# A change to a kernel

A Trainium2 kernel in Tile for eight cores. Each change is traced through the code before it is run; then its result is given, and at the end why.

## The inputs

From the reference program:

~~~python
kernel_name = 'mk_recurrent_d1_jaxref_r8_c8ed87'
~~~

The reference program's inputs, by name, type and shape, before any split over the cores:

~~~text
L0_attn_x: bfloat16 [1, 1024, 512]
L0_attn_wq: bfloat16 [512, 512]
L0_attn_bq: bfloat16 [512]
L0_attn_wk: bfloat16 [512, 128]
L0_attn_bk: bfloat16 [128]
L0_attn_wv: bfloat16 [512, 128]
L0_attn_bv: bfloat16 [128]
L0_ffn_W: bfloat16 [512, 512]
L0_ffn_b: bfloat16 [512]
L0_ffn_A: bfloat16 [8, 512, 16]
L0_ffn_B: bfloat16 [8, 16, 512]
L0_ffn_p_scores: bfloat16 [8]
~~~

## The kernel

This version passes the check below.

~~~python
import contextlib
import numpy as np
import concourse.bass as bass
from concourse import mybir
from concourse.replica_groups import get_cc_xor_peer_info
F32, BF, FH = mybir.dt.float32, mybir.dt.bfloat16, mybir.dt.float16
ALU = mybir.AluOpType
ACTF = mybir.ActivationFunctionType
ET = mybir.EngineType
SHIFT = 45.0
def input_shard_spec():
    return {}
def rope_tables():
    inv = 1.0 / 10000.0 ** (np.arange(0, 16, 2, dtype=np.float32) / 16)
    ang = np.arange(1024, dtype=np.float32)[None, :] * inv[:, None]
    c8, s8 = np.cos(ang), np.sin(ang)
    cs = np.concatenate([c8, c8, -s8, s8]).astype(np.float16)
    return np.tile(cs, (4, 2)), np.ascontiguousarray(cs.T)
def kernel(tc, ins, outs):
    nc = tc.nc
    ins = {k: v[tuple([slice(None)] * len(v.shape))] for k, v in ins.items()}
    x = ins["L0_attn_x"][0]
    out = outs[0][0]
    wq, bq, wk, bk, wv, bv = (ins["L0_attn_" + n] for n in ("wq", "bq", "wk", "bk", "wv", "bv"))
    W, b, A, Bm, ps = (ins["L0_ffn_" + n] for n in ("W", "b", "A", "B", "p_scores"))
    ktab_np, qtab_np = rope_tables()
    ktab_d = nc.inline_tensor(ktab_np, name="ktab")
    qtab_d = nc.inline_tensor(qtab_np, name="qtab")
    id_d = nc.inline_tensor(np.eye(128, dtype=np.float16), name="idh")
    with contextlib.ExitStack() as es:
        cst = es.enter_context(tc.sbuf_pool(name="cst", bufs=1))
        wrk = es.enter_context(tc.sbuf_pool(name="wrk", bufs=3))
        pp = es.enter_context(tc.sbuf_pool(name="pp", bufs=5))
        psS = es.enter_context(tc.psum_pool(name="psS", bufs=2))
        psA = es.enter_context(tc.psum_pool(name="psA", bufs=1))
        psW = es.enter_context(tc.psum_pool(name="psW", bufs=2))
        es.enter_context(tc.manual_schedule(engines={ET.PE, ET.Activation, ET.DVE, ET.Pool, ET.SP}))
        def sb(shape, dt, name):
            return cst.tile(shape, dt, name=name)
        xs = [sb([128, 512], BF, f"x{j}") for j in range(8)]
        ktab = sb([128, 1024], FH, "ktab_s")
        qtab = sb([128, 32], FH, "qtab_s")
        idh = sb([128, 128], FH, "idh_s")
        wk_r = sb([128, 4, 128], BF, "wk_r")
        wv_r = sb([128, 4, 128], BF, "wv_r")
        wq_r = sb([128, 4, 512], BF, "wq_r")
        bqb = sb([1, 512], BF, "bqb")
        bfb = sb([128, 512], BF, "bfb")
        bkr = sb([1, 128], BF, "bkr")
        bvb = sb([128, 128], BF, "bvb")
        WT = sb([128, 4, 512], BF, "WT")
        A_r = sb([128, 4, 8, 16], BF, "A_r")
        B_r = sb([128, 512], BF, "B_r")
        p_c = sb([128, 1], BF, "p_c")
        wq_v = wq.rearrange("(c p) n -> p c n", p=128)
        def arms():
            for arm in tc.SwitchCoreId([ET.SP], n=128):
                rank = arm.logical % 8
                def lx(j):
                    g = (rank + j) % 8
                    nc.sync.dma_start(out=xs[j][:], in_=x[g * 128:(g + 1) * 128, :])
                yield rank * 128, lx
        nc.scalar.preload_act_table_set("natural_log_exp_and_others")
        for o, lx in arms():
            lx(0)
            lx(1)
        nc.scalar.dma_start(out=idh[:], in_=id_d[:, :])
        nc.scalar.dma_start(out=wk_r[:], in_=wk.rearrange("(c p) n -> p c n", p=128))
        for o, lx in arms():
            nc.sync.dma_start(out=qtab[:], in_=qtab_d[o:o + 128, :])
            nc.sync.dma_start(out=ktab[:, 0:128], in_=ktab_d[:, o:o + 128])
        nc.scalar.dma_start(out=wq_r[:, :, 0:256], in_=wq_v[:, :, 0:256])
        nc.scalar.dma_start(out=wq_r[:, :, 256:512], in_=wq_v[:, :, 256:512])
        tc.no_sync_barrier()
        for o, lx in arms():
            lx(2)
            lx(3)
            nc.sync.dma_start(out=wv_r[:], in_=wv.rearrange("(c p) n -> p c n", p=128))
            nc.sync.dma_start(out=ktab[:, 128:1024], in_=ktab_d[:, o + 128:o + 1024])
        nc.sync.dma_start_transpose(out=WT[:], in_=W)
        for o, lx in arms():
            for j in range(4, 8):
                lx(j)
        nc.sync.dma_start(out=bfb[:], in_=b.unsqueeze(0).broadcast_to([128, 512]))
        for c in range(4):
            nc.sync.dma_start(out=A_r[:, c], in_=A[:, c * 128:(c + 1) * 128, :].rearrange("e p r -> p e r"))
        nc.sync.dma_start(out=B_r[:], in_=Bm.rearrange("e r o -> (e r) o"))
        nc.sync.dma_start(out=p_c[:], in_=ps.unsqueeze(1).broadcast_to([8, 16]).unsqueeze(2))
        nc.sync.dma_start(out=bvb[:], in_=bv.unsqueeze(0).broadcast_to([128, 128]))
        warm = sb([128, 512], BF, "warm")
        nc.gpsimd.memset(warm[:], 0.0)
        ones = sb([1, 128], FH, "ones")
        nc.gpsimd.memset(ones[:], 1.0)
        nc.gpsimd.dma_start(out=bqb[:], in_=bq.unsqueeze(0))
        nc.gpsimd.dma_start(out=bkr[:], in_=bk.unsqueeze(0))
        vaug = sb([128, 8, 8, 32], BF, "vaug")
        nc.gpsimd.memset(vaug[:, :, :, 16:32], 0.0)
        nc.gpsimd.memset(vaug[:, :, :, 16:17], 1.0)
        bkx = sb([1, 2, 4, 2, 16], BF, "bkx")
        dst, src = bkx[:].rearrange("p f j u d -> p (f j) u d"), bkr[:].rearrange("p (g d) -> p g d", d=16)
        nc.gpsimd.tensor_copy(out=dst[:, :, 0, :], in_=src)
        for h in range(2):
            nc.gpsimd.tensor_copy(out=dst[:, :, 1, h * 8:h * 8 + 8], in_=src[:, :, 8 - h * 8:16 - h * 8])
        Sb, Pb = {}, {}
        for i in range(2):
            Sb[i] = psS.tile([128, 2, 512], F32, name="S")
        def dummy(n, cols=512):
            for i in range(n):
                nc.tensor.matmul(Sb[1][:, 1, 0:cols], lhsT=warm[:, 0:128], rhs=warm[:, 0:cols], start=True, stop=True)
        def dummy2(n):
            d = psW.tile([128, 512], F32, name="dmy", tag="w")
            for i in range(n):
                nc.tensor.matmul(d[:], lhsT=warm[:, 0:128], rhs=warm[:], start=True, stop=True)
        dummy(8)
        wkx = sb([128, 4, 2, 4, 2, 16], BF, "wkx")
        def expand(eng, dst, src):
            eng(out=dst[:, :, 0, :], in_=src)
            for h in range(2):
                eng(out=dst[:, :, 1, h * 8:h * 8 + 8], in_=src[:, :, 8 - h * 8:16 - h * 8])
        def act_copy(out, in_):
            nc.scalar.activation(out=out, in_=in_, func=ACTF.Copy)
        khat = sb([128, 2, 1024], FH, "khat")
        xnT = [sb([128, 4, 128], FH, f"xnT{j}") for j in range(8)]
        xn = [sb([128, 512], FH, f"xn{j}") for j in range(8)]
        mv = sb([128, 8, 2], F32, "mv")
        lv = sb([128, 1], F32, "lv")
        rs = sb([128, 8], F32, "rs")
        nb = sb([128, 1], F32, "nb")
        epsb = sb([128, 1], F32, "epsb")
        shb = sb([128, 1], F32, "shb")
        nc.vector.memset(epsb[:], 1e-5)
        half = sb([128, 3], F32, "half")
        nc.vector.memset(half[:, 0:1], -0.5)
        nc.vector.memset(half[:, 1:3], 0.5)
        nc.vector.memset(shb[:], -SHIFT)
        def stats(j):
            st = wrk.tile([128, 6], F32, name="st")
            nc.vector.bn_stats(out=st[:], in_=xs[j][:])
            nc.vector.bn_aggr(out=mv[:, j], in_=st[:])
        def rstd0():
            nc.scalar.activation(out=lv[:], in_=mv[:, 0, 1:2], func=ACTF.Ln, bias=epsb[:])
            nc.scalar.activation(out=rs[:, 0:1], in_=lv[:], func=ACTF.Exp, scale=-0.5)
        sts = {}
        def bn1(j):
            sts[j] = wrk.tile([128, 6], F32, name="st")
            nc.vector.bn_stats(out=sts[j][:], in_=xs[j][:])
        def LNs(j):
            bn1(j)
            bn2(j)
        def bn2(j):
            nc.vector.bn_aggr(out=mv[:, j], in_=sts[j][:])
            nc.gpsimd.tensor_scalar(out=mv[:, j, 1:2], in0=mv[:, j, 1:2], scalar1=1e-5, scalar2=None, op0=ALU.add)
            nc.gpsimd.tensor_tensor(out=rs[:, j:j + 1], in0=mv[:, j, 1:2], in1=half[:, 0:1], op=ALU.pow)
        def norm(j):
            nc.vector.tensor_scalar(out=xn[j][:], in0=xs[j][:], scalar1=mv[:, j, 0:1], scalar2=rs[:, j:j + 1],
                                    op0=ALU.subtract, op1=ALU.mult)
        def norm_act(j):
            nc.gpsimd.tensor_scalar(out=nb[:], in0=mv[:, j, 0:1], scalar1=rs[:, j:j + 1], scalar2=-1.0,
                                    op0=ALU.mult, op1=ALU.mult)
            nc.scalar.activation(out=xn[j][:], in_=xs[j][:], func=ACTF.Identity, scale=rs[:, j:j + 1], bias=nb[:])
        def TD(j):
            nc.sync.dma_start_transpose(out=xnT[j][:], in_=xn[j][:])
        def T(j, act=False):
            tp = psW.tile([128, 4, 128], FH, name="tp", tag="w")
            for c in range(4):
                nc.tensor.transpose(tp[:, c, :], xn[j][:, c * 128:(c + 1) * 128], idh[:])
            (act_copy if act else nc.vector.tensor_copy)(out=xnT[j][:], in_=tp[:])
        def Kmm(j, kp, halves=(0, 1)):
            for f in halves:
                for c in range(4):
                    nc.tensor.matmul(kp[:, f, :], lhsT=wkx[:, c, f].rearrange("p j u d -> p (j u d)"),
                                     rhs=xnT[j][:, c, :], start=c == 0, stop=c == 3)
        def Kev(j, kp, halves=(0, 1)):
            for f in halves:
                nc.vector.scalar_tensor_tensor(out=khat[:, f, j * 128:(j + 1) * 128], in0=kp[:, f], scalar=bkc[:, f:f + 1],
                                               in1=ktab[:, j * 128:(j + 1) * 128], op0=ALU.add, op1=ALU.mult)
        def K(j, f):
            kp = psW.tile([128, 2, 128], F32, name="kp", tag="w")
            Kmm(j, kp, (f,))
            Kev(j, kp, (f,))
        def V(j, act=False, vp=None):
            if vp is None:
                vp = psW.tile([128, 128], F32, name="vp", tag="w")
            for c in range(4):
                nc.tensor.matmul(vp[:], lhsT=xnT[j][:, c, :], rhs=wv_r[:, c, :], start=c == 0, stop=c == 3)
            (act_copy if act else nc.vector.tensor_copy)(out=vaug[:, j, :, 0:16],
                                                         in_=vp[:].rearrange("p (g d) -> p g d", d=16))
        qz = sb([128, 2, 2, 4, 128], FH, "qz")
        mask = sb([128, 2], F32, "mask")
        nc.vector.memset(mask[:], 0.0)
        for g in range(4):
            nc.vector.memset(mask[32 * g:32 * g + 32, g % 2:g % 2 + 1], 1.0)
        qr = sb([128, 2, 4, 4, 2, 2, 8], FH, "qr")
        def qbias(f, qp):
            nc.tensor.matmul(qp[f][:], lhsT=ones[:], rhs=bqb[:, f * 256:(f + 1) * 256],
                             start=True, stop=False)
        def qmm(f, qp):
            for c in range(4):
                nc.tensor.matmul(qp[f][:], lhsT=xnT[0][:, c, :], rhs=wq_r[:, c, f * 256:(f + 1) * 256],
                                 start=False, stop=c == 3)
        def qrope(f, qp):
            qv = qp[f][:].rearrange("p (h d) -> p h d", d=16)
            t1 = wrk.tile([128, 4, 4, 16], FH, name="t1")
            t2 = wrk.tile([128, 4, 4, 16], FH, name="t2")
            cosb = qtab[:, 0:16].unsqueeze(1).broadcast_to([128, 16, 16])
            nc.vector.tensor_tensor(out=t1[:].rearrange("p j r d -> p (j r) d"), in0=qv, in1=cosb, op=ALU.mult)
            t2v = t2[:].rearrange("p j r d -> p (j r) d")
            for h in range(2):
                sinb = qtab[:, 16 + h * 8:24 + h * 8].unsqueeze(1).broadcast_to([128, 16, 8])
                nc.vector.tensor_tensor(out=t2v[:, :, h * 8:h * 8 + 8], in0=qv[:, :, 8 - h * 8:16 - h * 8], in1=sinb, op=ALU.mult)
            return t1, t2
        def qadd(f, t1, t2):
            o = qr[:, f].rearrange("p r j u h e -> p r j u (h e)")
            for u in range(2):
                nc.vector.tensor_tensor(out=o[:, :, :, u], in0=t1[:].rearrange("p j r d -> p r j d"),
                                        in1=t2[:].rearrange("p j r d -> p r j d"), op=ALU.add)
        qts = {}
        def qT(f, pool, tag):
            qt = qts[f] = pool.tile([128, 4, 128], FH, name=f"qt{f}", tag=tag)
            for r in range(4):
                nc.tensor.transpose(qt[:, r, :], qr[:, f, r].rearrange("p j u h e -> p (j u h e)"), idh[:])
        def qTc(f):
            for jj in range(2):
                nc.vector.tensor_scalar(out=qz[:, f, jj], in0=qts[f][:], scalar1=mask[:, jj:jj + 1], scalar2=None, op0=ALU.mult)
        order = [(0, 0), (1, 0), (0, 1), (1, 1)] + [(j, f) for j in range(2, 6) for f in range(2)] + [(6, 0), (7, 0)]
        units = [(j, f, jj) for j, f in order for jj in range(2)] + [(j, 1, jj) for jj in range(2) for j in (6, 7)]
        acc = {}
        def QK(i):
            j, f, jj = units[i]
            if i > 1:
                Sb[i] = psS.tile([128, 2, 512], F32, name="S")
            S = Sb[i]
            for u in range(2):
                nc.tensor.matmul(S[:, u, :], lhsT=khat[64 * u:64 * u + 64, f, j * 128:(j + 1) * 128],
                                 rhs=qz[64 * u:64 * u + 64, f, jj].rearrange("p r q -> p (r q)"),
                                 start=True, stop=True, tile_position=(64 * u, 0))
        def EXP(i):
            P = Pb[i] = pp.tile([128, 2, 512], BF, name="P")
            nc.scalar.activation(out=P[:], in_=Sb[i][:], func=ACTF.Exp, scale=0.25, bias=-SHIFT)
        npv = [0, 0]
        def PV(i):
            j, f, jj = units[i]
            if f not in acc:
                acc[f] = psA.tile([128, 4, 4, 32], F32, name=f"acc{f}", tag=f"a{f}")
            for u in range(2):
                for r in range(4):
                    k = npv[f]
                    o = Tl[:, u, r, :] if i >= 30 else acc[f][:, jj + 2 * u, r, 0:17]
                    nc.tensor.matmul(o, lhsT=Pb[i][:, u, r * 128:(r + 1) * 128], rhs=vaug[:, j, f * 4 + jj + 2 * u, 0:17],
                                     start=k == 0 or (f == 1 and k == 112), stop=k == 127 or (f == 1 and k == 111))
                    npv[f] += 1
        g_t = sb([128, 512], F32, "g_t")
        xg = sb([128, 512], F32, "xg")
        z = sb([128, 512], F32, "z")
        m = sb([128, 512], F32, "m")
        uT = sb([128, 128], FH, "uT")
        def zmm(k):
            sl = slice(k * 128, (k + 1) * 128)
            for c in range(4):
                nc.tensor.matmul(zt[:, sl], lhsT=xnT[0][:, c, :], rhs=WT[:, c, sl], start=c == 0, stop=c == 3)
        def zev():
            nc.vector.tensor_tensor(out=z[:], in0=zt[:], in1=bfb[:], op=ALU.add)
        def ffu():
            up = psW.tile([128, 128], F32, name="up", tag="w")
            for c in range(4):
                nc.tensor.matmul(up[:], lhsT=A_r[:, c].rearrange("p e r -> p (e r)"), rhs=xnT[0][:, c, :],
                                 start=c == 0, stop=c == 3)
            nc.vector.tensor_scalar(out=uT[:], in0=up[:], scalar1=p_c[:], scalar2=None, op0=ALU.mult)
        def ffm():
            mp = psW.tile([128, 512], F32, name="mp", tag="w")
            nc.tensor.matmul(mp[:], lhsT=uT[:], rhs=B_r[:], start=True, stop=True)
            nc.vector.tensor_copy(out=m[:], in_=mp[:])
        fs = {}
        n2 = sb([128, 2], F32, "n2")
        nr = sb([128, 2], F32, "nr")
        def ffsq(src, col, k):
            junk = wrk.tile([128, 512], F32, name="junk")
            nc.vector.scalar_tensor_tensor(out=junk[:], in0=src[:], scalar=k, in1=src[:], op0=ALU.mult, op1=ALU.mult,
                                           accum_out=n2[:, col:col + 1])
        def ffn2():
            nc.gpsimd.tensor_tensor(out=nr[:], in0=n2[:], in1=half[:, 1:3], op=ALU.pow)
        def ffn3():
            gm = sb([128, 1], F32, "gm")
            nc.vector.tensor_scalar(out=gm[:], in0=nr[:, 1:2], scalar1=1e-6, scalar2=None, op0=ALU.add)
            nc.vector.reciprocal(out=gm[:], in_=gm[:])
            nc.vector.tensor_scalar(out=gm[:], in0=gm[:], scalar1=nr[:, 0:1], scalar2=1.0, op0=ALU.mult, op1=ALU.min)
            h = fs["h"] = sb([128, 512], F32, "h")
            nc.vector.scalar_tensor_tensor(out=h[:], in0=m[:], scalar=gm[:], in1=z[:], op0=ALU.mult, op1=ALU.add)
        def ffn4():
            e = fs["e"] = sb([128, 512], F32, "e")
            nc.scalar.activation(out=e[:], in_=fs["h"][:], func=ACTF.Exp, scale=-1.0)
        def ffn5(q):
            e, h = fs["e"], fs["h"]
            sl = slice(q * 128, (q + 1) * 128)
            nc.vector.tensor_scalar(out=e[:, sl], in0=e[:, sl], scalar1=1.0, scalar2=None, op0=ALU.add)
            nc.vector.reciprocal(out=e[:, sl], in_=e[:, sl])
            nc.gpsimd.tensor_tensor(out=g_t[:, sl], in0=h[:, sl], in1=e[:, sl], op=ALU.mult)
            gv = g_t[:, sl].rearrange("p (g r d) -> p g r d", r=4, d=16)
            bb = bvb[:, q * 32:(q + 1) * 32].rearrange("p (g d) -> p g d", d=16).unsqueeze(2).broadcast_to([128, 2, 4, 16])
            xv = xg[:, sl].rearrange("p (g r d) -> p g r d", r=4, d=16)
            nc.gpsimd.tensor_tensor(out=xv, in0=gv, in1=bb, op=ALU.mult)
            nc.gpsimd.tensor_tensor(out=xg[:, sl], in0=xg[:, sl], in1=xs[0][:, sl], op=ALU.add)
        ob = [sb([128, 256], BF, f"ob{f}") for f in range(2)]
        rcv = [sb([128, 7, 256], BF, f"rcv{f}") for f in range(2)]
        def accv(f, jj):
            v = acc[f][:].rearrange("q (u j) r e -> q u j r e", j=2)
            return v[:, :, jj]
        def piece31(Tl):
            S = sb([128, 2, 4, 17], F32, "S31")
            nc.vector.tensor_tensor(out=S[:], in0=Tl[:], in1=TS[:], op=ALU.add)
            piece(1, 1, S[:])
        def piece(f, jj=None, src=None):
            n = 4 if jj is None else 2
            if src is None:
                src = acc[f][:] if jj is None else accv(f, jj)
            def cols(t):
                t = t[:, f * 256:(f + 1) * 256] if t.shape[1] == 512 else t
                if jj is None:
                    return t.rearrange("q (g c) -> q g c", g=4)
                return t.rearrange("q (u j c) -> q u j c", u=2, j=2)[:, :, jj]
            rc = wrk.tile([128, n, 4], F32, name=f"rc{n}")
            nc.vector.reciprocal(out=rc[:].unsqueeze(3), in_=src[:, :, :, 16:17])
            s = wrk.tile([128, n, 4, 16], F32, name=f"s{n}")
            s2 = s[:].rearrange("q j r d -> q j (r d)")
            nc.vector.tensor_tensor(out=s[:], in0=src[:, :, :, 0:16],
                                    in1=cols(g_t[:]).rearrange("q j (r d) -> q j r d", r=4), op=ALU.mult)
            nc.vector.tensor_tensor(out=s[:], in0=s[:], in1=rc[:].unsqueeze(3).broadcast_to([128, n, 4, 16]), op=ALU.mult)
            nc.vector.tensor_tensor(out=cols(ob[f][:]), in0=s2, in1=cols(xg[:]), op=ALU.add)
        def gather(f, tcc):
            for arm in tc.SwitchCoreId([ET.Pool], n=128):
                rank = arm.logical % 8
                if rank == 0:
                    tcc.wait_entry_barrier(synchronizes=[rcv[f][:]])
                    n = 0
                    for r in range(1, 8):
                        n += get_cc_xor_peer_info(arm.logical - rank + r, r).peer_dma_mask.bit_count()
                    tcc.wait_inc(tcc.sems[f], n, acquire=[rcv[f][:]])
                else:
                    p = get_cc_xor_peer_info(arm.logical, rank)
                    tcc.remote_dma(rcv[f][:, rank - 1, :], ob[f][:], remote_sem=tcc.sems[f], pid=p.peer_pid,
                                   routing_id=p.peer_routing_id, dma_engine_mask=p.peer_dma_mask)
            for arm in tc.SwitchCoreId([ET.SP], n=128):
                if arm.logical % 8 == 0:
                    nc.sync.dma_start(out=out[0:128, f * 256:(f + 1) * 256], in_=ob[f][:])
                    nc.sync.dma_start(out=out[128:1024, f * 256:(f + 1) * 256].rearrange("(s p) c -> p s c", p=128),
                                      in_=rcv[f][:])
        qp = [psA.tile([128, 256], F32, name=f"qp{f}", tag=f"a{f}") for f in range(2)]
        stats(0)
        rstd0()
        norm(0)
        expand(act_copy, wkx[:].rearrange("p c f j u d -> p (c f j) u d"), wk_r[:].rearrange("p c (g d) -> p (c g) d", d=16))
        LNs(1)
        T(0)
        norm_act(1)
        qbias(0, qp)
        qmm(0, qp)
        kp0 = Sb[0][:, 1, 0:256].rearrange("p (f n) -> p f n", f=2)
        Kmm(0, kp0)
        t0 = qrope(0, qp)
        qadd(0, *t0)
        bkp = Sb[0][:, 0, 0:2]
        for f in range(2):
            nc.tensor.matmul(bkp[:, f:f + 1], lhsT=bkx[:, f].rearrange("p j u d -> p (j u d)"), rhs=ones[:, 0:1],
                             start=True, stop=True)
        bkc = sb([128, 2], F32, "bkc")
        act_copy(bkc[:], bkp)
        qbias(1, qp)
        qmm(1, qp)
        T(1, act=True)
        qT(0, psA, "a0")
        V(0, act=True, vp=Sb[1][:, 0, 0:128])
        Kev(0, kp0)
        qTc(0)
        QK(0)
        QK(1)
        kp1 = psW.tile([128, 2, 128], F32, name="kp", tag="w")
        Kmm(1, kp1)
        dm = psA.tile([128, 512], F32, name="dm", tag="a0")
        def fill(n):
            for i in range(n):
                nc.tensor.matmul(dm[:], lhsT=warm[:, 0:128], rhs=warm[:], start=True, stop=True)
        EXP(0)
        t1 = qrope(1, qp)
        qadd(1, *t1)
        Kev(1, kp1, (0,))
        fill(1)
        QK(2)
        qT(1, psW, "w")
        EXP(1)
        Kev(1, kp1, (1,))
        qTc(1)
        V(1)
        LNs(2)
        QK(3)
        zt = psA.tile([128, 512], F32, name="zt", tag="a1")
        zmm(0)
        zmm(1)
        LNs(3)
        norm(2)
        pieces = {}
        def at(i, *fns):
            pieces.setdefault(i, []).extend(fns)
        for j, u0, u1, uv in ((2, 4, 6, 5), (3, 8, 10, 11), (4, 12, 14, 15), (5, 16, 18, 19), (6, 20, 23, 22), (7, 21, 24, 25)):
            at(u0, lambda j=j: K(j, 0))
            at(u1, lambda j=j: K(j, 1))
            at(uv, lambda j=j: V(j))
        at(2, lambda: zmm(2))
        at(3, lambda: T(2), lambda: norm(3), lambda: TD(3), lambda: zmm(3))
        pieces[4].insert(0, zev)
        at(4, lambda: LNs(4))
        at(6, lambda: norm(4), lambda: TD(4))
        at(7, ffu, lambda: LNs(5))
        at(9, lambda: norm(5), lambda: TD(5), ffm, lambda: ffsq(z, 0, 0.25))
        at(11, lambda: LNs(6))
        at(12, lambda: ffsq(m, 1, 1.0), ffn2)
        at(13, lambda: norm(6), lambda: TD(6), lambda: LNs(7), lambda: dummy2(1))
        at(15, lambda: norm(7), lambda: TD(7), ffn3)
        at(17, lambda: dummy2(1))
        at(18, ffn4)
        at(19, lambda: ffn5(0))
        at(20, lambda: ffn5(1))
        at(22, lambda: ffn5(2))
        at(25, lambda: ffn5(3))
        for i in range(26, 30):
            at(i, lambda: dummy2(1))
        at(28, lambda: piece(0))
        def unit(i):
            if i > 1:
                EXP(i)
            if 4 <= i + 2 < 32:
                QK(i + 2)
            if i == 2:
                PV(0)
            if i > 1:
                PV(i - 1)
            for fn in pieces.get(i, []):
                fn()
        for i in range(16):
            unit(i)
        with tc.collective(replica_groups=[list(range(8))], shared_outs=[r[:] for r in rcv], sems=2) as tcc:
            for i in range(16, 32):
                unit(i)
                if i == 29:
                    gather(0, tcc)
                    Tl = psW.tile([128, 2, 4, 17], F32, name="Tl", tag="w")
                if i == 30:
                    TS = sb([128, 2, 4, 17], F32, "TS")
                    nc.vector.tensor_copy(out=TS[:], in_=accv(1, 1)[:, :, :, 0:17])
                    piece(1, 0)
            PV(31)
            piece31(Tl)
            gather(1, tcc)
~~~

## The check

Each version is built for the chip and then run in the instruction-level simulator with its race detector on. The run must end, and the outputs must be finite and agree with the reference within bounds. A version can fail by a data race, a semaphore race, a deadlock, NaN or inf, wrong values, a read of memory that it has not written, or a refusal by the build. The simulator fills memory that was never written with NaN and refuses most reads of bytes that still belong to an earlier tile. Tile gives a tile its slot at its first write; tiles of one tag take their slots in the order in which the code first writes them, while other ready work may be reordered; a deadlock over slots is found when the kernel is built.

## Change 1, to the kernel above

~~~diff
--- before.py
+++ after.py
@@ -27,6 +27,7 @@
     ktab_d = nc.inline_tensor(ktab_np, name="ktab")
     qtab_d = nc.inline_tensor(qtab_np, name="qtab")
     id_d = nc.inline_tensor(np.eye(128, dtype=np.float16), name="idh")
+    id32_d = nc.inline_tensor(np.eye(128, dtype=np.float32), name="idf")
     with contextlib.ExitStack() as es:
         cst = es.enter_context(tc.sbuf_pool(name="cst", bufs=1))
         wrk = es.enter_context(tc.sbuf_pool(name="wrk", bufs=3))
@@ -41,6 +42,7 @@
         ktab = sb([128, 1024], FH, "ktab_s")
         qtab = sb([128, 32], FH, "qtab_s")
         idh = sb([128, 128], FH, "idh_s")
+        idf = sb([128, 128], F32, "idf_s")
         wk_r = sb([128, 4, 128], BF, "wk_r")
         wv_r = sb([128, 4, 128], BF, "wv_r")
         wq_r = sb([128, 4, 512], BF, "wq_r")
@@ -86,6 +88,7 @@
             nc.sync.dma_start(out=A_r[:, c], in_=A[:, c * 128:(c + 1) * 128, :].rearrange("e p r -> p e r"))
         nc.sync.dma_start(out=B_r[:], in_=Bm.rearrange("e r o -> (e r) o"))
         nc.sync.dma_start(out=p_c[:], in_=ps.unsqueeze(1).broadcast_to([8, 16]).unsqueeze(2))
+        nc.sync.dma_start(out=idf[:], in_=id32_d[:, :])
         nc.sync.dma_start(out=bvb[:], in_=bv.unsqueeze(0).broadcast_to([128, 128]))
         warm = sb([128, 512], BF, "warm")
         nc.gpsimd.memset(warm[:], 0.0)
@@ -247,7 +250,7 @@
                     k = npv[f]
                     o = Tl[:, u, r, :] if i >= 30 else acc[f][:, jj + 2 * u, r, 0:17]
                     nc.tensor.matmul(o, lhsT=Pb[i][:, u, r * 128:(r + 1) * 128], rhs=vaug[:, j, f * 4 + jj + 2 * u, 0:17],
-                                     start=k == 0 or (f == 1 and k == 112), stop=k == 127 or (f == 1 and k == 111))
+                                     start=k == 0, stop=k == 127 or (f == 1 and k == 111))
                     npv[f] += 1
         g_t = sb([128, 512], F32, "g_t")
         xg = sb([128, 512], F32, "xg")
@@ -305,10 +308,6 @@
         def accv(f, jj):
             v = acc[f][:].rearrange("q (u j) r e -> q u j r e", j=2)
             return v[:, :, jj]
-        def piece31(Tl):
-            S = sb([128, 2, 4, 17], F32, "S31")
-            nc.vector.tensor_tensor(out=S[:], in0=Tl[:], in1=TS[:], op=ALU.add)
-            piece(1, 1, S[:])
         def piece(f, jj=None, src=None):
             n = 4 if jj is None else 2
             if src is None:
@@ -388,51 +387,50 @@
         qT(1, psW, "w")
         EXP(1)
         Kev(1, kp1, (1,))
+        bn1(2)
         qTc(1)
+        bn2(2)
         V(1)
-        LNs(2)
         QK(3)
         zt = psA.tile([128, 512], F32, name="zt", tag="a1")
         zmm(0)
         zmm(1)
+        norm(2)
         LNs(3)
-        norm(2)
         pieces = {}
         def at(i, *fns):
             pieces.setdefault(i, []).extend(fns)
-        for j, u0, u1, uv in ((2, 4, 6, 5), (3, 8, 10, 11), (4, 12, 14, 15), (5, 16, 18, 19), (6, 20, 23, 22), (7, 21, 24, 25)):
+        at(2, lambda: zmm(2))
+        at(3, lambda: zmm(3), lambda: norm(3), lambda: TD(3))
+        at(4, lambda: T(2), zev, lambda: LNs(4))
+        for j, u0, uv, u1 in ((2, 5, 6, 7), (3, 8, 9, 10), (4, 12, 13, 14), (5, 16, 17, 18), (6, 20, 22, 23), (7, 21, 24, 25)):
             at(u0, lambda j=j: K(j, 0))
             at(u1, lambda j=j: K(j, 1))
             at(uv, lambda j=j: V(j))
-        at(2, lambda: zmm(2))
-        at(3, lambda: T(2), lambda: norm(3), lambda: TD(3), lambda: zmm(3))
-        pieces[4].insert(0, zev)
-        at(4, lambda: LNs(4))
-        at(6, lambda: norm(4), lambda: TD(4))
-        at(7, ffu, lambda: LNs(5))
-        at(9, lambda: norm(5), lambda: TD(5), ffm, lambda: ffsq(z, 0, 0.25))
-        at(11, lambda: LNs(6))
-        at(12, lambda: ffsq(m, 1, 1.0), ffn2)
-        at(13, lambda: norm(6), lambda: TD(6), lambda: LNs(7), lambda: dummy2(1))
-        at(15, lambda: norm(7), lambda: TD(7), ffn3)
-        at(17, lambda: dummy2(1))
-        at(18, ffn4)
-        at(19, lambda: ffn5(0))
-        at(20, lambda: ffn5(1))
-        at(22, lambda: ffn5(2))
-        at(25, lambda: ffn5(3))
+        at(6, lambda: norm(4), lambda: TD(4), lambda: LNs(5))
+        at(8, lambda: ffsq(z, 0, 0.25))
+        at(9, lambda: norm(5), lambda: TD(5))
+        at(10, lambda: LNs(6))
+        at(11, ffu, lambda: LNs(7))
+        at(13, lambda: norm(6), lambda: TD(6))
+        at(14, lambda: norm(7), lambda: TD(7))
+        at(15, ffm, lambda: ffsq(m, 1, 1.0), ffn2)
+        at(18, ffn3)
+        at(20, ffn4)
+        at(21, lambda: ffn5(0))
+        at(23, lambda: ffn5(1))
+        at(24, lambda: ffn5(2))
+        at(26, lambda: ffn5(3))
         for i in range(26, 30):
             at(i, lambda: dummy2(1))
-        at(28, lambda: piece(0))
+        at(27, lambda: piece(0))
         def unit(i):
             if i > 1:
                 EXP(i)
             if 4 <= i + 2 < 32:
                 QK(i + 2)
-            if i == 2:
-                PV(0)
-            if i > 1:
-                PV(i - 1)
+            for k in {2: [0, 1], 19: [18, 19]}.get(i, [i - 1] if 2 < i < 19 else [i] if i > 19 else []):
+                PV(k)
             for fn in pieces.get(i, []):
                 fn()
         for i in range(16):
@@ -440,13 +438,14 @@
         with tc.collective(replica_groups=[list(range(8))], shared_outs=[r[:] for r in rcv], sems=2) as tcc:
             for i in range(16, 32):
                 unit(i)
+                if i == 27:
+                    gather(0, tcc)
                 if i == 29:
-                    gather(0, tcc)
-                    Tl = psW.tile([128, 2, 4, 17], F32, name="Tl", tag="w")
-                if i == 30:
                     TS = sb([128, 2, 4, 17], F32, "TS")
                     nc.vector.tensor_copy(out=TS[:], in_=accv(1, 1)[:, :, :, 0:17])
                     piece(1, 0)
-            PV(31)
-            piece31(Tl)
+                    Tl = psW.tile([128, 2, 4, 17], F32, name="Tl", tag="w")
+                    nc.tensor.matmul(Tl[:].rearrange("q u r e -> q (u r e)"), lhsT=idf[:],
+                                     rhs=TS[:].rearrange("q u r e -> q (u r e)"), start=True, stop=False)
+            piece(1, 1, Tl[:])
             gather(1, tcc)
~~~

### Trace

1. The hunks, in order.
- `id32_d`: a float32 identity in DRAM.
- `idf`: a `[128, 128]` F32 tile in `cst`, 512 B per partition.
- An SP DMA fills `idf` between the `p_c` and `bvb` loads.
- `PV`: `start` loses the `k == 112` case of f=1.
- `piece31` and its tile `S31` go.
- Prologue: `LNs(2)` is split into `bn1(2)` and `bn2(2)` around `qTc(1)`, and `norm(2)` moves before `LNs(3)`.
- `pieces`: new trip numbers for K, V, T, TD, LN, FF and `piece(0)`.
- `unit`: a new PV lag. It touches tags `w`, `a0`, `a1`, `S` and `P`.
- Tail: `gather(0)` moves from trip 29 to 27. `TS` and `piece(1, 0)` move from 30 to 29. An FP32 matmul writes `Tl` with `start=True, stop=False`, and `piece(1, 1, Tl[:])` reads `Tl` directly.

2. `idf`. Its writer is `nc.sync.dma_start(out=idf[:], in_=id32_d[:, :])`, with equal shapes and equal dtypes, so no cast is asked of an SP DMA. The only reader is the seed matmul, later in code, under the same name. Tile tracks that dependency. SBUF gains 512 B and loses `S31`'s 544 B, so space does not grow.

3. PV coverage. The selector is `{2: [0, 1], 19: [18, 19]}.get(i, [i - 1] if 2 < i < 19 else [i] if i > 19 else [])`. Trip 2 gives 0, 1; trip 3 gives 2; trip 18 gives 17; trip 19 gives 18, 19; trip 20 gives 20; trip 31 gives 31. Each unit appears once and in ascending order, so removing the trailing `PV(31)` loses nothing.

4. Unit numbers. `order` has 14 entries, which give units 0 to 27: (0,0) 0-1, (1,0) 2-3, (0,1) 4-5, (1,1) 6-7, (2,0) 8-9, (2,1) 10-11, and so on to (6,0) 24-25 and (7,0) 26-27. Then 28 is (6,1,0), 29 is (7,1,0), 30 is (6,1,1), 31 is (7,1,1). For f=1 the units are 4-7, 10-11, 14-15, 18-19, 22-23, 28-31. On a quick look 4-7 give four units, the four pairs through 22-23 give eight, and 28-31 give four: 16 in all, so `npv` runs 0 to 127. Unit 29 ends at k=111 and unit 30 begins at 112.

5. Is `khat` written before each `QK`? `QK(i + 2)` runs in trip i before that trip's pieces.
- j=2: `K(2,0)` in 5, `QK(8)` in 6; `K(2,1)` in 7, `QK(10)` in 8.
- j=3: 8 against `QK(12)` in 10; 10 against `QK(14)` in 12.
- j=4: 12 against 14; 14 against 16.
- j=5: 16 against 18; 18 against 20.
- j=6: 20 against `QK(24)` in 22; 23 against `QK(28)` in 26.
- j=7: 21 against `QK(26)` in 24; 25 against `QK(29)` in 27.

All of them precede the read.

6. Is `vaug` written before each `PV`? The tuple is now read as `j, u0, uv, u1`. V(2) in 6, PV(8) in 9. V(3) in 9, PV(12) in 13. V(4) in 13, PV(16) in 17. V(5) in 17, PV(20) in 20. V(6) in 22, PV(24) in 24. V(7) in 24, PV(26) in 26. The lag of zero is met with at least one trip to spare.

7. Normalised inputs. `T(2)` runs in trip 4 after `norm(2)` in the prologue, and `K(2,0)` follows in 5. TD(3) 3 against K 8; TD(4) 6 against 12; TD(5) 9 against 16; TD(6) 13 against 20; TD(7) 14 against 21. Statistics precede each norm: LNs(4) 4/6, LNs(5) 6/9, LNs(6) 10/13, LNs(7) 11/14. `bn2(2)` uses `sts[2]` from `bn1(2)`, with no other `st` write between them. Every transpose is issued from SP in one stream and before the collective opens at trip 16.

8. Feed-forward order. `zmm(2)` in 2, `zmm(3)` in 3, `zev` in 4, `ffsq(z)` in 8. `ffu` in 11, `ffm`, `ffsq(m)` and `ffn2` in 15, `ffn3` in 18, `ffn4` in 20. `ffn5(0..3)` in 21, 23, 24, 26. `piece(0)` in 27 needs quarters 0 and 1 of `g_t` and `xg`; `piece(1, 0)` after 29 needs quarters 2 and 3. All are written earlier.

9. Can tag `a1` deadlock? It has one slot: `qp1`, `zt`, `acc1`. `acc1` is first written by `PV(4)`, in trip 5 before its pieces; the last read of `zt` is `zev` in trip 4. `zev` precedes in code and needs only `zmm` and `bfb`. For `a0`, `dm` is written only in the prologue and `acc0` begins in trip 2. No cycle.

10. Tags `w`, `S` and `P`. In the prologue `V(1)` takes the slot of `kp1`, whose last reader `Kev(1, kp1, (1,))` stands earlier on VectorE. The inserted `bn1(2)` waits only for an SP load queued before any TD. Later `w` tiles are each written and read within one helper. `QK(i+2)` needs the S slot that `EXP(i)`, just issued, frees. `PV(i)` needs `EXP(i)`, also earlier. P has 5 slots and at most about three are live. No wait points backwards in code.

11. Are the accumulators complete when read? `piece(0)` in trip 27 follows `PV(27)`, the last f=0 unit. After trip 29, `PV(28)` and `PV(29)` have finished jj=0 of f=1, so `piece(1, 0)` reads complete sums. `accv(1, 1)` then holds j=0..5, and TS copies columns 0:17, all written. Only j=6, 7 of jj=1 remain, which are units 30 and 31.

12. The seed. `rhs=TS[:]...` is [128, 136] FP32 in SBUF and `lhsT=idf[:]` is [128, 128] FP32, so dtypes match. The output is 544 B in one bank, below 2 KiB, and FP32. Identity transposed times TS is TS. Neither operand has an unwritten byte, so zero products bring in no NaN.

13. Does removing `start` at k=112 break accumulation? The Trainium skill's PSUM page says a matmul with first_mm clears the bank's bits and then sets them on its columns, and one without it adds where the bit is set. The seed covers all eight 17-column slices, so each first PV(30) write adds to TS, and PV(31) adds again. A surviving `start` would have wiped the seed; it is gone. `acc[1]` still has `k == 0` for its own bank and `stop` at 111. `Tl` ends with k=127. TensorE matmuls complete in program order, and Tile tracks the tile.

14. Values. The former result was `Tl + TS`; the new one puts the same sum into `Tl`. The sums carry a factor near exp(-45), about 3e-20, well inside FP32's normal range. The skill does not detail an FP32 matmul's rounding, but a rounding of the seed would scale numerator and denominator terms only slightly.

15. Reads of `Tl`. `piece(1, 1, Tl[:])` gives shape [128, 2, 4, 17]; `src[:, :, :, 16:17]` is its last column. The VectorE multiplication has one PSUM input and `g_t` from SBUF, within the one-PSUM-input rule. Does the bank collide with PE? PV(31) is the last writer and Tile orders the read after it. While PE seeds `Tl`, VectorE reads `acc[1]`, a different live tile in another bank.

16. `gather(0)` at 27 follows `piece(0)`, which writes `ob[0]`. GpSimd's last compute, `ffn5(3)`, is in trip 26, so rank 0's blocking wait holds up no local producer. SP has no later TD. Semaphore `sems[0]`, its count and its order before `gather(1)` stay the same.

17. Weighing: no failing step was found. The riskiest new access is the FP32 seed into `Tl` with PV accumulating on it; `start=k == 0` together with the seed's `start=True, stop=False` closes it. A remaining doubt is some builder rule on FP32 and BF16 writes in one accumulation group, which no printed line shows. The forecast is a pass.

Verdict before the run: it passes the check (chance of passing: 85 in 100).

### Result

The version passed the check.

## Why change 1 passed

A near version deadlocked:

~~~text
concourse.bass_interp.DeadlockException: Deadlock detected!
Tile acc1_1962 (needed by I-1963, InstMatmult from kernel.py::252) is waiting for a slot of tag 'a1' of pool 'psA' (bufs=1); all of that tag's slots are held by zt_1889.
If the tiles on a line above must be live at the same time, raise bufs= for their tag or give some of them another tag.
Core 0, ins I-1964, InstMatmult from kernel.py::252 deadlocked waiting for instruction I-1963, InstMatmult from kernel.py::252 to start in instruction I-1964
Core 0, ins I-1965, InstMatmult from kernel.py::252 deadlocked waiting for instruction I-1964, InstMatmult from kernel.py::252 to start in instruction I-1965
[cut]
~~~

From that version to this one:

~~~diff
--- before.py
+++ after.py
@@ -417,5 +417,4 @@
         at(15, ffm, lambda: ffsq(m, 1, 1.0), ffn2)
         at(18, ffn3)
-        at(19, lambda: dummy2(1))
         at(20, ffn4)
         at(21, lambda: ffn5(0))
@@ -431,9 +430,6 @@
             if 4 <= i + 2 < 32:
                 QK(i + 2)
-            if i == 2:
-                PV(0)
-                PV(1)
-            if i > 1:
-                PV(i)
+            for k in {2: [0, 1], 19: [18, 19]}.get(i, [i - 1] if 2 < i < 19 else [i] if i > 19 else []):
+                PV(k)
             for fn in pieces.get(i, []):
                 fn()
~~~

The easiest place to break is the single slot of tag `a1`, which passes from `zt` to `acc1`. `zev` is the last reader of `zt`, and it stands in trip 4's pieces. `units[4]` is (0, 1, 0), so `PV(4)` is the first write of `acc1`. The line `for k in {2: [0, 1], 19: [18, 19]}.get(i, [i - 1] if 2 < i < 19 ...)` puts `PV(4)` in trip 5, after `zev`.

The near version ran `PV(i)` for every `i > 1`, so `PV(4)` came in trip 4 before the pieces. Its message says `acc1_1962` waits for the `a1` slot held by `zt_1889`.

The cut message does not show the rest of the cycle. Likely, `at(4, lambda: T(2), zev, ...)` closes it: `T(2)`'s transposes follow `PV(4)` on TensorE, and VectorE reaches `zev` only after `T(2)`'s copy. The rule of one slot comes from the message; the order comes from the code.

The new seed is also sound: the identity matmul with `start=True` covers all 136 columns of `Tl`, and units 30 and 31 have no second `start`. The Trainium skill's PSUM page gives an identity matmul with `first_mm` as one of two ways to bring in a nonzero seed.

On a chip. No chip run of this version is shown, and a pass in the simulator leaves that open.

The trace in hindsight. The forecast was right. Step 9 decided it: `acc1` begins in trip 5, `zev` reads `zt` in trip 4. It did not mention that `T(2)` precedes `zev` in trip 4, which does no harm once `PV(4)` comes later. Steps 12 and 13 close the seed.

Step 10 is false in "Later `w` tiles are each written and read within one helper": nothing reads the tile of `dummy2`, and `Tl` is seeded in trip 29, added to by `PV(30)` and `PV(31)` and read by the last `piece`. Its conclusion stands, since `Tl` is the last tile of the tag and `dummy2`'s slot is free after its matmul. Step 7's "Every transpose is issued from SP" holds for the DMA transposes only; `T(2)` transposes on TensorE.

Step 16 is false in "rank 0's blocking wait" as far as the count goes: by default `tcc.wait_inc` executes nothing and holds no engine, and later accesses of `rcv[f]` wait. Its conclusion stands.

Step 17's doubt about FP32 and BF16 matmuls in one group is settled for the build and the simulator. Step 14's rounding guess is settled only as far as the check's bounds.

To carry over. When the lag of accumulating matmuls changes in a kernel whose accumulator shares a one-slot tag with an earlier tile, find the trip of the accumulator's first write. Check that the earlier tile's last reader precedes it and is not queued behind work that follows that write on the other engine.
